# A change to a kernel

A Trainium2 kernel in raw Bass. Each change is traced through the code before it is run; then its result is given, and at the end why.

## The inputs

From the reference program:

~~~python
kernel_name = 'mk_decoder_preln_d1_seqx_r4_12dfd0'
~~~

The reference program's inputs, by name, type and shape:

~~~text
x: float32 [8, 256, 256]
ctx_1024: float32 [8, 256, 256]
mask_BxSxS2_bk1: bool [8, 256, 256]
L0_attn_W_K: float32 [16, 64, 256]
L0_attn_W_Q: float32 [16, 64, 256]
L0_attn_W_V: float32 [16, 64, 256]
L0_attn_W_O: float32 [256, 1024]
L0_xattn_wq: float32 [256, 256]
L0_xattn_bq: float32 [256]
L0_xattn_wk: float32 [256, 256]
L0_xattn_bk: float32 [256]
L0_xattn_wv: float32 [256, 256]
L0_xattn_bv: float32 [256]
L0_xattn_wo: float32 [256, 256]
L0_xattn_bo: float32 [256]
L0_ffn_router_w: float32 [8, 256]
L0_ffn_router_b: float32 [8]
L0_ffn_w1: float32 [8, 2048, 256]
L0_ffn_b1: float32 [8, 2048]
L0_ffn_w2: float32 [8, 256, 1024]
L0_ffn_b2: float32 [8, 256]
~~~

## The kernel

This version passes the check below. Parts that the changes do not touch are left out, as marked.

~~~python
from contextlib import ExitStack
import concourse.bass as bass
from concourse import mybir
F32 = mybir.dt.float32
BF16 = mybir.dt.bfloat16
I32 = mybir.dt.int32
U8 = mybir.dt.uint8
ALU = mybir.AluOpType
ACT = mybir.ActivationFunctionType
AX_X = mybir.AxisListType.X
P = 128
B, S, D = 8, 256, 256
T = S // P
KT = D // P
H, DH = 16, 64
PAIRS = H // 2
CDH = D // H
HPC = P // CDH
GROUP = 4
E, HID = 8, 1024
TOK = B * S
EPS = 1e-5
BIG = 1e30
XBIG = 1e20
REGION = TOK + P
NTILE = 2 * TOK // P + E - 1
NTAB = NTILE + 1
PAIRED = (NTILE - 3) // 2
L1_ORDER = (0, 2, 1, 3)
ROW = D + E + 1
U = 2 * H
S_RING, P_RING = 3, 8
T_RING = 4
QK_FILLS, FILLS = 8, 12
FILL_BANK = (3, 4, 5, 0, 1, 2, 3, 5, 0, 1, 3, 5)
ROUTER_AT = {0: (0, 1), 1: (2,), 2: (3,), 7: (4, 5), 8: (6, 7), 9: (8, 9), 10: (10, 11), 11: (12, 13),
             12: (14, 15, 16), 14: (17, 18), 15: (19, 20), 16: (21, 22), 17: (23, 24), 18: (25, 26, 27)}
ROUTER_STEPS = 28
RSTD_AT, TURN_AT, EVAC_AT, LOGITS_AT, EXP_AT, RANK_AT = 0, 4, 4, 6, 13, 15
LAG_T, LAG_V = 3, 5
class Signal:
    def __init__(self, sem, per, off=0):
        self.sem, self.per, self.off = sem, per, off
    def at(self, b, n):
        return b * self.per + (n + self.off)
def build(nc, x, ctx_t, mask, wq, wk, wv, wo, cwq, cwk, cwv, cwo, cbq, cbk, cbv, cbo,
          rw, rb, w1, b1, w2, b2, out):
    stack = ExitStack()
    with stack:
        def sb(name, shape, dt=F32):
            return stack.enter_context(nc.sbuf_tensor(name, shape, dt))
        def sig(name, per, off=0):
            return Signal(stack.enter_context(nc.semaphore(name)), per, off)
        bank = [stack.enter_context(nc.psum_tensor(f"bank{i}", [P, 512], F32)) for i in range(8)]
        dispatched = nc.dram_tensor("dispatched", [E * REGION + P, ROW], F32).ap()
        w_qkv = sb("w_qkv", [P, 3, KT, H * DH])
# ... lines 57 to 66 left out
        before = sb("before", [P, P], BF16)
        ones = sb("ones", [P, P], BF16)
        neg_half = sb("neg_half", [P, T])
        rev = sb("rev", [P, T, E])
        region0 = sb("region0", [P, T, E])
        token = sb("token", [P, T], I32)
        pad_rows = sb("pad_rows", [P, ROW])
        x_in = sb("x_in", [P, T, D])
        x_norm = sb("x_norm", [P, T, D])
        x_norm_T = sb("x_norm_T", [P, KT, S])
        ctxT_in = sb("ctxT_in", [P, KT, S])
        mask_in = sb("mask_in", [P, T, S], U8)
        cmask = sb("cmask", [P, T, S])
        xn = sb("xn", [P, T, D])
        xnT = sb("xnT", [P, KT, S])
        q_pad = sb("q_pad", [P, PAIRS, 2, S])
        k_T = sb("k_T", [P, PAIRS, S])
        v_sb = sb("v_sb", [P, T, H * DH])
        z_T = sb("z_T", [P, PAIRS, S])
        x1 = sb("x1", [P, T, D])
        cq_T = sb("cq_T", [P, KT, S])
        cq_pad = sb("cq_pad", [P, KT, HPC, S])
# ... lines 89 to 110 left out
        v2 = sb("v2", [P, T])
        mi = sb("mi", [P, T])
        e2 = sb("e2", [P, T])
        pw1 = sb("pw1", [P, T])
        pw2 = sb("pw2", [P, T])
        run = sb("run", [P, E])
        rank = sb("rank", [P, T, E])
        slotf = sb("slotf", [P, 2, T])
        slot_i = sb("slot_i", [P, 2, T], I32)
        w1_ring = sb("w1_ring", [P, 2, KT * 2 * HID])
        w2_ring = sb("w2_ring", [P, 2, (HID // P) * D])
        b2_ring = sb("b2_ring", [P, 2, D])
        prob = w1_ring[:, 1, :].rearrange("p (k n) -> p k n", n=512)
        prob_T = w2_ring[:, 1, :].rearrange("p (k n) -> p k n", n=512)
        b1_ring = cq_pad[:].rearrange("p k h s -> p (k h s)").rearrange("p (r n) -> p r n", r=2)
        arena = w_qkv[:].rearrange("p a k n -> p (a k n)")
        hb = [arena[:, 2048 * i:2048 * (i + 1)] for i in range(2)]
        hsil = arena[:, 4096:5120]
        xe_T = [arena[:, 5120 + 256 * i:5376 + 256 * i] for i in range(2)]
        arena2 = q_pad[:].rearrange("p a k n -> p (a k n)")
        hid = [arena2[:, 1024 * i:1024 * (i + 1)] for i in range(2)]
        hid_T = arena2[:, 2048:3072]
        y1 = arena2[:, 3072:3328]
        y2 = [arena2[:, 3328 + 256 * i:3584 + 256 * i] for i in range(2)]
        xe = [buf[:].rearrange("p a b -> p (a b)")[:, 0:ROW] for buf in (ctxT_in, x_in)]
        tails = x_norm_T[:].rearrange("p a b -> p (a b)")[:, 0:NTAB * (E + 1)].rearrange("p (j e) -> p j e", j=NTAB)
        ids = sb("ids", [P, 1], I32)
        cnt_i = sb("cnt_i", [1, E], I32)
        til_i = sb("til_i", [1, E], I32)
        til_f = sb("til_f", [1, E])
        one8 = sb("one8", [1, E])
        cum_f = sb("cum_f", [1, E])
        cum_i = sb("cum_i", [1, E], I32)
        jj = sb("jj", [1, NTAB])
        ge, get_ = (v_sb[0:1, i, 0:NTAB * E].rearrange("p (j e) -> p j e", j=NTAB) for i in range(2))
        ef = sb("ef", [1, NTAB])
        fin_t = sb("fin_t", [1, NTAB])
        lt8 = sb("lt8", [1, NTAB])
        loc = sb("loc", [1, NTAB])
        e7 = sb("e7", [1, NTAB])
        rowf = sb("rowf", [1, NTAB])
        tile_e = sb("tile_e", [1, NTAB], I32)
        tile_slot = sb("tile_slot", [1, NTAB], I32)
        tile_row = sb("tile_row", [1, NTAB], I32)
        qk_in = sig("qk_in", 0)
        v_in = sig("v_in", 0)
        w_in = sig("w_in", 0)
        ident_ready = sig("ident_ready", 0)
        q_zeroed = sig("q_zeroed", 0)
        consts = sig("consts", 0)
        passed = sig("passed", 0)
        x_loaded = sig("x_loaded", 16)
        x_norm_loaded = sig("x_norm_loaded", 16)
        ctx_loaded = sig("ctx_loaded", 16)
        mask_loaded = sig("mask_loaded", 16)
        ln_chain = [sig(f"ln{i}_chain", 2) for i in (1, 2, 3)]
        var_ready = [sig(f"var{i}_ready", 1) for i in (1, 2, 3)]
        rstd_ready = [sig(f"rstd{i}_ready", 1) for i in (1, 2, 3)]
        xn_ready = [sig(f"xn{i}_ready", 1) for i in (1, 2, 3)]
        turned = [sig(f"turned{i}", 1) for i in (1, 2, 3)] + [sig("ctx_turned", 1)]
        xnT_ready = [sig(f"xn{i}T_ready", 1) for i in (1, 2, 3)] + [sig("ctxT_ready", 1)]
        fill_done = sig("fill_done", FILLS)
        q_evac = sig("q_evac", 8)
        kv_evac = sig("kv_evac", 8)
        scores_ready = sig("scores_ready", U)
        masked_ready = sig("masked_ready", U, 3)
        exp_ready = sig("exp_ready", U)
        recip_ready = sig("recip_ready", H)
        norm_ready = sig("norm_ready", H)
        pt_ready = sig("pt_ready", U, P_RING)
        pt_evac_act = sig("pt_evac_act", U // 4, 4)
        pt_evac_dve = sig("pt_evac_dve", U - U // 4, 4)
        pv_done = sig("pv_done", U, T_RING)
        o_evac = sig("o_evac", PAIRS + H // GROUP, 2)
        attn_out = sig("attn_out", 1)
# ... lines 186 to 213 left out
        table_chain = stack.enter_context(nc.semaphore("table_chain"))
        pads_done = sig("pads_done", 0)
        w_loaded = sig("w_loaded", 48)
# ... lines 217 to 232 left out
        NW = 12
        def evacs(u):
            return (u + 1) // 4, u + 1 - (u + 1) // 4
        def wait_evac(eng, b, u):
            if u % 4 == 3:
                eng.wait_ge(pt_evac_act.sem, pt_evac_act.at(b, evacs(u)[0]))
            else:
                eng.wait_ge(pt_evac_dve.sem, pt_evac_dve.at(b, evacs(u)[1]))
        def blocks(u):
            return 3 if u < H else 4
        def before_ring(u, ring):
            return u - ring + 1 if u % H >= ring else u - u % H
        def fill_bank(n):
            return bank[FILL_BANK[n]]
        block = stack.enter_context(nc.Block())
        @block.sync
        def _(sp):
            sp.sem_inc(x2_free.sem, 1)
            sp.dma_start(x_norm[:], x[0]).then_inc(x_norm_loaded.sem, 16)
            sp.dma_start(w_qkv[:, 0], wq).then_inc(qk_in.sem, 16)
            sp.dma_start(w_qkv[:, 1], wk).then_inc(qk_in.sem, 16)
            sp.dma_start(w_qkv[:, 2], wv).then_inc(v_in.sem, 16)
            sp.dma_start(wo_sb[:], wo).then_inc(w_in.sem, 16)
            for i, w in enumerate((cwq, cwk, cwv, cwo)):
# ... lines 257 to 265 left out
            sp.dma_start(dispatched[E * REGION:E * REGION + P, :], pad_rows[:]).then_inc(pads_done.sem, 16)
            def load_w(e):
                slot = e % 2
                sp.dma_start(w1_ring[:, bass.ds(slot, 1), :], w1[bass.ds(e, 1)].rearrange("e p n -> p e n")).then_inc(w_loaded.sem, 16)
                sp.dma_start(w2_ring[:, bass.ds(slot, 1), :], w2[bass.ds(e, 1)].rearrange("e p n -> p e n")).then_inc(w_loaded.sem, 16)
                sp.dma_start(b2_ring[:, bass.ds(slot, 1), :],
                             b2[bass.ds(e, 1), :].rearrange("e n -> () e n").broadcast_to((P, 1, D))).then_inc(w_loaded.sem, 16)
            def load_b1(e):
                sp.dma_start(b1_ring[:, bass.ds(e % 2, 1), :],
                             b1[bass.ds(e, 1), :].rearrange("e n -> () e n").broadcast_to((P, 1, 2 * HID))).then_inc(b1_loaded.sem, 16)
            def came(e):
                sp.wait_ge(w_loaded.sem, w_loaded.at(e, 48))
                sp.sem_inc(passed.sem, 1)
                sp.wait_ge(b1_loaded.sem, b1_loaded.at(e, 16))
                sp.sem_inc(passed.sem, 1)
            sp.dma_start(x_in[:], x[0]).then_inc(x_loaded.sem, 16)
            sp.dma_start(ctxT_in[:], ctx_t[0]).then_inc(ctx_loaded.sem, 16)
            sp.dma_start(mask_in[:], mask[0]).then_inc(mask_loaded.sem, 16)
            load_w(0)
            def batch(b, last=False):
                if not last:
                    sp.wait_ge(turned[0].sem, turned[0].at(b, 1))
                    sp.dma_start(x_norm[:], x[b + 1]).then_inc(x_norm_loaded.sem, 16)
                    sp.wait_ge(x1_done.sem, x1_done.at(b, 1))
                    sp.dma_start(x_in[:], x[b + 1]).then_inc(x_loaded.sem, 16)
                    sp.wait_ge(ckv_done.sem, ckv_done.at(b, 2))
                    sp.dma_start(ctxT_in[:], ctx_t[b + 1]).then_inc(ctx_loaded.sem, 16)
                sp.wait_ge(cq_evac.sem, cq_evac.at(b, 2))
                for h8 in range(HPC):
                    r = slice(h8 * CDH, (h8 + 1) * CDH)
                    sp.dma_start(cq_pad[r, :, h8, :], cq_T[r, :, :]).then_inc(cq_spread.sem, 16)
                if not last:
                    sp.wait_ge(cmask_ready.sem, cmask_ready.at(b, 1))
                    sp.dma_start(mask_in[:], mask[b + 1]).then_inc(mask_loaded.sem, 16)
                sp.wait_ge(x2_ready.sem, x2_ready.at(b, 1))
                sp.dma_start(out[bass.ds(b * S, S), :].rearrange("(t p) d -> p t d", p=P), x2[:]).then_inc(x2_stored.sem, 16)
                sp.wait_ge(x2_stored.sem, x2_stored.at(b, 16))
                sp.sem_inc(x2_free.sem, 1)
            with sp.Fori(0, B - 1) as b:
                batch(b)
            batch(B - 1, last=True)
            load_b1(0)
            sp.wait_ge(tables.sem, 1)
            with sp.Fori(0, E // 2) as e:
                n = sp.value_load(cnt_i[0:1, bass.ds(e, 1)], min_val=0, max_val=TOK)
                sp.dma_start(dispatched[bass.ds(e * REGION + n, P), :], pad_rows[:]).then_inc(pads_done.sem, 16)
            came(0)
            sp.wait_ge(xt_ready.sem, 1)
            load_w(1)
            load_b1(1)
            sp.wait_ge(tables.sem, 2)
            with sp.Fori(2, E) as e:
                n = sp.value_load(cum_i[0:1, bass.ds(e - 2, 1)], min_val=0, max_val=NTILE)
                sp.wait_ge(y1_ready.sem, n + 1)
# ... lines 320 to 324 left out
        def _(pool):
# ... lines 326 to 329 left out
            g.affine_select(out=ident[:], in_=ident[:], compare_op=ALU.not_equal, fill=1.0, base=0,
                            pattern=[[-1, P]], channel_multiplier=1).then_inc(ident_ready.sem, 1)
            g.memset(q_pad[:], 0.0).then_inc(q_zeroed.sem, 1)
            def rsqrt(b, n):
                pool.wait_ge(var_ready[n - 1].sem, var_ready[n - 1].at(b, 1))
                g.tensor_tensor(rstd[:], ve[:], neg_half[:], ALU.pow).then_inc(rstd_ready[n - 1].sem, 1)
# ... lines 336 to 363 left out
            def scatter(b):
                pool.wait_ge(rows_ready.sem, rows_ready.at(b, 1))
                pool.wait_ge(slots_ready.sem, slots_ready.at(b, 1))
                pool.sem_inc(passed.sem, 1)
                for k in range(2):
                    for t in range(T):
                        g.indirect_dma_start(dispatched[:, :], bass.IndirectOffsetOnAxis(ap=slot_i[:, k, t:t + 1], axis=0),
                                             rows[:, t, :], None).then_inc(scattered.sem, 16)
            def batch(b, first=False, last=False):
                for h in range(H):
                    k = h % P_RING
                    pool.wait_ge(recip_ready.sem, recip_ready.at(b, h + 1))
                    for t, cols in enumerate((slice(0, P), slice(P, 3 * P))):
                        ins = g.tensor_tensor(prob[:, k, cols], prob[:, k, cols],
                                              recip[:, k, t:t + 1].broadcast_to((P, (t + 1) * P)), ALU.mult)
                    ins.then_inc(norm_ready.sem, 1)
                    if h == RSTD_AT and not first:
                        rsqrt(b - 1, 3)
                if not last:
                    rsqrt(b + 1, 1)
                if not first:
                    scatter(b - 1)
                rsqrt(b, 2)
                pool.wait_ge(xn_ready[1].sem, xn_ready[1].at(b, 1))
                for t in range(T):
                    ins = g.tensor_tensor(x1[:, t], x1[:, t], cbo_sb[:], ALU.add)
                ins.then_inc(x1b_done.sem, 1)
                pool.wait_ge(mask_loaded.sem, mask_loaded.at(b, 16))
                pool.sem_inc(passed.sem, 1)
                g.tensor_scalar(cmask[:], mask_in[:], XBIG, None, ALU.mult).then_inc(cmask_ready.sem, 1)
                if not first:
                    pool.wait_ge(scattered.sem, scattered.at(b - 1, 64))
                    pool.sem_inc(rows_free.sem, 1)
# ... lines 397 to 404 left out
            def copy_tail(i, c):
                pool.wait_ge(xe_loaded[c % 2].sem, xe_loaded[c % 2].at(i, 16 * (c // 2 + 1)))
                g.tensor_copy(tails[:, bass.ds(i * 2 + c, 1), :].rearrange("p o n -> p (o n)").bitcast(I32),
                              xe[c % 2][:, D:ROW].bitcast(I32)).then_inc(tail_copied.sem, 1)
            def add_out(j, p, first=False):
# ... lines 410 to 412 left out
                pool.wait_ge(tail_copied.sem, tail_copied.at(j, 1))
                g.tensor_copy(ids[:], tails[:, bass.ds(j, 1), E:E + 1].rearrange("p o n -> p (o n)").bitcast(I32)).then_inc(ids_ready.sem, 1)
                pool.wait_ge(y2_ready.sem, y2_ready.at(j, 1))
                pool.sem_inc(passed.sem, 1)
# ... lines 417 to 423 left out
            add_out(0, 0, first=True)
            with pool.Fori(0, PAIRED) as i:
                copy_tail(i, 3)
                add_out(i * 2 + 1, 1)
# ... lines 428 to 430 left out
            add_out(NTILE - 1, 0)
            pool.wait_ge(added.sem, 16 * NTILE)
        @block.scalar
        def _(act):
            a = nc.scalar
            act.sem_inc(o_evac.sem, 2)
            act.sem_inc(pt_evac_act.sem, 4)
            def evac_xnT(b, n, src):
                act.wait_ge(turned[n - 1].sem, turned[n - 1].at(b, 1))
                dst = x_norm_T if n == 1 else xnT
                a.copy(dst[:].rearrange("p k s -> p (k s)"), src[:]).then_inc(xnT_ready[n - 1].sem, 1)
            def evac_q(b, f):
                act.wait_ge(fill_done.sem, fill_done.at(b, 2 * f + 1))
                src = fill_bank(2 * f)[:].rearrange("p (c s) -> p c s", c=2)
                for par in range(2):
                    r = slice(64 * par, 64 * par + 64)
                    a.mul(q_pad[r, 2 * f:2 * f + 2, par, :], src[r], -float(DH) ** -0.5).then_inc(q_evac.sem, 1)
            def exps(b, u):
                k = u % H % P_RING
                act.wait_ge(masked_ready.sem, masked_ready.at(b, u + 1))
                w = P if u < H else S
                for t in range(T):
                    lo = t * w
                    hi = lo + w if u >= H else (t + 1) * (t + 2) // 2 * P
                    pr = prob[:, k, lo:hi]
                    if u < H:
                        ins = a.activation(pr, pr, ACT.Exp, bias=nmax[:, k, t:t + 1], scale=-1.0,
# ... lines 458 to 461 left out
            def evac_pt(b, u):
                n = blocks(u) * P
                act.wait_ge(pt_ready.sem, pt_ready.at(b, u + 1))
                act.wait_ge(pv_done.sem, pv_done.at(b, before_ring(u, T_RING)))
                a.copy(prob_T[:, u % H % T_RING, 0:n], bank[4 + u % 2][:, 0:n]).then_inc(pt_evac_act.sem, 1)
            def heads(b, u0, router=False):
                for s in range(u0, u0 + H + LAG_V + 1):
                    if s < u0 + H:
                        exps(b, s)
                    if router and s == EVAC_AT:
                        evac_xnT(b - 1, 3, bank[3])
                    if router and s == EXP_AT:
                        exp_difference(b - 1)
                    u = s - LAG_T
                    if u0 <= u < u0 + H and u % 4 == 3:
                        evac_pt(b, u)
                    u = s - LAG_V - 1
                    if u >= u0 and u0 < H and u % 2 == 1:
                        act.wait_ge(pv_done.sem, pv_done.at(b, u + 1))
                        j = u // 2
                        a.copy(z_T[:, j], bank[6 + j % 2][:, 0:S]).then_inc(o_evac.sem, 1)
                    if u >= u0 and u0 >= H and u % GROUP == GROUP - 1:
                        act.wait_ge(pv_done.sem, pv_done.at(b, u + 1))
                        j = PAIRS + (u - H) // GROUP
                        a.copy(o_T[:, j - PAIRS], bank[6 + j % 2][:, 0:S]).then_inc(o_evac.sem, 1)
            def exp_difference(b):
                act.wait_ge(d_ready.sem, d_ready.at(b, 1))
                a.activation(e2[:], v2[:], ACT.Exp).then_inc(e2_ready.sem, 1)
            def batch(b, first=False, last=False):
                heads(b, 0, router=not first)
                if not last:
                    evac_xnT(b + 1, 1, bank[6])
                for m in range(KT):
                    act.wait_ge(ckv_done.sem, ckv_done.at(b, 1))
                    a.activation(ck_T[:, m], bank[1][:, m * S:(m + 1) * S], ACT.Identity,
                                 bias=cbk_sb[:, m:m + 1]).then_inc(ck_evac.sem, 1)
                if not last:
                    evac_q(b + 1, 0)
                evac_xnT(b, 2, bank[7])
                if not last:
                    for f in range(1, 4):
                        evac_q(b + 1, f)
                heads(b, H)
                evac_xnT(b, 4, bank[7])
            evac_xnT(0, 1, bank[7])
            act.wait_ge(q_zeroed.sem, 1)
            for f in range(4):
                evac_q(0, f)
            act.wait_ge(w_in.sem, 16 * NW)
            act.wait_ge(consts.sem, 17)
            batch(0, first=True)
            with act.Fori(1, B - 1) as b:
                batch(b)
            batch(B - 1, last=True)
            evac_xnT(B - 1, 3, bank[3])
            exp_difference(B - 1)
            act.wait_ge(tables.sem, 1)
            with act.Fori(E // 2, E) as e:
                n = act.value_load(cnt_i[0:1, bass.ds(e, 1)], min_val=0, max_val=TOK)
                act.dma_start(dispatched[bass.ds(e * REGION + n, P), :], pad_rows[:]).then_inc(pads_done.sem, 16)
            act.wait_ge(tables.sem, 2)
            act.wait_ge(pads_done.sem, 16 * (E + 1))
# ... lines 524 to 527 left out
            def load_tile(i, c):
                j, p = i * 2 + c, c % 2
                r = act.value_load(tile_row[0:1, bass.ds(j, 1)], min_val=0, max_val=E * REGION)
                act.dma_start(xe[p], dispatched[bass.ds(r, P), :]).then_inc(xe_loaded[p].sem, 16)
            def front(j, p):
                act.wait_ge(xt_ready.sem, xt_ready.at(j, 1))
                act.wait_ge(l1_ready.sem, l1_ready.at(j, -4))
                a.copy(xe_T[p], bank[6][:, 0:KT * P]).then_inc(xt_evac.sem, 1)
            def silu(j, p, half):
                act.wait_ge(hb_ready.sem, hb_ready.at(j, 2 * half + 1))
                act.wait_ge(hid_ready.sem, hid_ready.at(j, -2 + half + 1))
                cols = slice(half * 512, (half + 1) * 512)
                a.activation(hsil[:, cols], hb[p][:, cols], ACT.Silu).then_inc(sil_ready.sem, 1)
            def back(j):
                act.wait_ge(tile_done.sem, tile_done.at(j, 0))
                for c in range(2):
                    act.wait_ge(ht_ready.sem, ht_ready.at(j, c + 1))
                    a.copy(hid_T[:, c * 512:(c + 1) * 512], bank[4 + c][:]).then_inc(ht_evac.sem, 1)
            def scale_y(j, p):
                e = act.value_load(tile_e[0:1, bass.ds(j, 1)], min_val=0, max_val=E - 1)
                act.wait_ge(y1_ready.sem, y1_ready.at(j, 1))
                act.wait_ge(tail_copied.sem, tail_copied.at(j, 1))
                act.wait_ge(ids_ready.sem, ids_ready.at(j, 0))
                w = x_norm_T[:].rearrange("p a b -> p (a b)")[:, bass.ds(j * (E + 1) + e, 1)]
                a.mul(y2[p], y1, w).then_inc(y2_ready.sem, 1)
            def step(i, c, next_=True, load=True):
                j, p = i * 2 + c, c % 2
                back(j - 1)
                silu(j, p, 0)
                if next_:
                    front(j + 1, 1 - p)
                silu(j, p, 1)
                if load:
                    act.wait_ge(tail_copied.sem, tail_copied.at(j, 2))
                    load_tile(i, c + 3)
                scale_y(j - 1, 1 - p)
# ... lines 564 to 582 left out
        def _(dve):
# ... lines 584 to 587 left out
            dve.sem_inc(rank_used.sem, 1)
            def stats(b, n, src):
                for t in range(T):
                    ins = v.bn_stats(st[:, t], src[:, t])
                ins.then_inc(ln_chain[n - 1].sem, 1)
            def aggregate(b, n):
                dve.wait_ge(ln_chain[n - 1].sem, ln_chain[n - 1].at(b, 1))
                dve.sem_inc(passed.sem, 1)
                for t in range(T):
                    ins = v.bn_aggr(mv[:, t], st[:, t])
                ins.then_inc(ln_chain[n - 1].sem, 1)
            def variance(b, n):
                dve.wait_ge(ln_chain[n - 1].sem, ln_chain[n - 1].at(b, 2))
                v.tensor_scalar(ve[:], mv[:, :, 1], EPS, None, ALU.add).then_inc(var_ready[n - 1].sem, 1)
            def normalise(b, n, src, dst):
                dve.wait_ge(rstd_ready[n - 1].sem, rstd_ready[n - 1].at(b, 1))
                for t in range(T):
                    ins = v.tensor_scalar(dst[:, t, 0:D], src[:, t], mv[:, t, 0:1], rstd[:, t:t + 1],
                                          ALU.subtract, ALU.mult)
                ins.then_inc(xn_ready[n - 1].sem, 1)
            def norm(b, n, src, dst):
                stats(b, n, src)
                aggregate(b, n)
                variance(b, n)
                normalise(b, n, src, dst)
            def evac_k(b, f):
                dve.wait_ge(fill_done.sem, fill_done.at(b, 2 * f + 2))
                v.tensor_copy(k_T[:, 2 * f:2 * f + 2].rearrange("p c s -> p (c s)"),
                              fill_bank(2 * f + 1)[:]).then_inc(kv_evac.sem, 1)
            def evac_v(b, f):
                t, half = divmod(f, 2)
                dve.wait_ge(fill_done.sem, fill_done.at(b, QK_FILLS + f + 1))
                v.tensor_copy(v_sb[:, t, half * 512:(half + 1) * 512], fill_bank(QK_FILLS + f)[:]).then_inc(kv_evac.sem, 1)
            def mask_max(b, u):
                k = u % H % P_RING
                dve.wait_ge(pt_ready.sem, pt_ready.at(b, before_ring(u, P_RING)))
                dve.wait_ge(scores_ready.sem, scores_ready.at(b, u + 1))
                dve.sem_inc(passed.sem, 1)
                for t in range(T):
                    if u < H:
                        cols, m = (slice(0, P), slice(P, 3 * P))[t], causal
                        ma = m[:, cols]
                    else:
                        cols = slice(t * S, (t + 1) * S)
                        ma = cmask[:, t]
# ... lines 633 to 635 left out
            def spread(c):
                return c[:].rearrange("p (t e) -> p t e", e=1).broadcast_to((P, T, E))
            def router(b, k):
# ... lines 639 to 679 left out
                elif k == 16:
                    v.tensor_tensor(hot[:], oh1[:], oh2[:], ALU.add).then_inc(hot_ready.sem, 1)
                    v.tensor_tensor(v2[:], v2[:], v1[:], ALU.subtract).then_inc(d_ready.sem, 1)
                    dve.sem_inc(rc.sem, 1)
                elif k == 17:
# ... lines 685 to 716 left out
            def heads(b, u0, with_router=False, last=False):
                for s in range(u0, u0 + H + LAG_T):
                    steps = ROUTER_AT.get(s, ()) if with_router else ()
                    if s < u0 + H:
                        mask_max(b, s)
                    if s == 2:
                        evac_v(b, 3)
                    if u0 == H and s == H + 2 and not last:
                        evac_k(b + 1, 3)
                    for k in steps[:1]:
                        router(b - 1, k)
                    h = s - 1
                    if u0 == 0 and 0 <= h < H:
                        k = h % H % P_RING
                        dve.wait_ge(exp_ready.sem, exp_ready.at(b, h + 1))
                        v.reciprocal(recip[:, k], psum_[:, k]).then_inc(recip_ready.sem, 1)
                    u = s - LAG_T
                    if u0 <= u < u0 + H and u % 4 != 3:
                        n = blocks(u) * P
                        dve.wait_ge(pt_ready.sem, pt_ready.at(b, u + 1))
                        dve.wait_ge(pv_done.sem, pv_done.at(b, before_ring(u, T_RING)))
                        v.tensor_copy(prob_T[:, u % H % T_RING, 0:n], bank[4 + u % 2][:, 0:n]).then_inc(pt_evac_dve.sem, 1)
                    for k in steps[1:]:
                        router(b - 1, k)
            def batch(b, first=False, last=False):
                heads(b, 0, with_router=not first)
                if not last:
                    dve.wait_ge(x_norm_loaded.sem, x_norm_loaded.at(b + 1, 16))
                    dve.sem_inc(passed.sem, 1)
                    norm(b + 1, 1, x_norm, x_norm)
                dve.wait_ge(x_loaded.sem, x_loaded.at(b, 16))
                dve.wait_ge(attn_out.sem, attn_out.at(b, 1))
                v.tensor_tensor(x1[:].rearrange("p t d -> p (t d)"), bank[0][:],
                                x_in[:].rearrange("p t d -> p (t d)"), ALU.add).then_inc(x1_done.sem, 1)
                dve.wait_ge(x1_done.sem, x1_done.at(b, 1))
                dve.sem_inc(passed.sem, 1)
                norm(b, 2, x1, xn)
                dve.wait_ge(ckv_done.sem, ckv_done.at(b, 2))
                for t in range(T):
                    v.tensor_tensor(cv_sb[:, t, :, 0:CDH],
                                    bank[2][:, t * D:(t + 1) * D].rearrange("p (h c) -> p h c", c=CDH),
                                    cbv_sb[:].rearrange("p (h c) -> p h c", c=CDH), ALU.add).then_inc(cv_evac.sem, 1)
                if not last:
                    evac_k(b + 1, 0)
                dve.wait_ge(cq_done.sem, cq_done.at(b, 1))
                for m in range(KT):
                    v.tensor_scalar(cq_T[:, m], bank[0][:, m * S:(m + 1) * S], cbq_sb[:, m:m + 1],
                                    -float(CDH) ** -0.5, ALU.add, ALU.mult).then_inc(cq_evac.sem, 1)
                if not last:
                    for f in range(1, 3):
                        evac_k(b + 1, f)
                dve.wait_ge(cmask_ready.sem, cmask_ready.at(b, 1))
                heads(b, H, last=last)
                if not last:
                    evac_v(b + 1, 0)
                for t in range(T):
                    dve.wait_ge(ctx_tr.sem, ctx_tr.at(b, t + 1))
                    o = bank[4 + t][:].rearrange("p (h c) -> p h c", c=32)
                    v.reciprocal(crec[:, t], o[:, :, CDH]).then_inc(crec_ready.sem, 1)
                for t in range(T):
                    dve.wait_ge(crec_ready.sem, crec_ready.at(b, t + 1))
                    o = bank[4 + t][:].rearrange("p (h c) -> p h c", c=32)
                    rc = crec[:, t].rearrange("p (h c) -> p h c", c=1).broadcast_to((P, H, CDH))
                    ins = v.tensor_tensor(ctx_sb[:, t], o[:, :, 0:CDH], rc, ALU.mult)
                ins.then_inc(ctx_ready.sem, 1)
                if not last:
                    evac_v(b + 1, 1)
                    evac_v(b + 1, 2)
                dve.wait_ge(cx_out.sem, cx_out.at(b, 1))
                dve.wait_ge(x1b_done.sem, x1b_done.at(b, 1))
                dve.wait_ge(x2_free.sem, x2_free.at(b, 0))
                v.tensor_tensor(x2[:].rearrange("p t d -> p (t d)"), bank[6][:],
                                x1[:].rearrange("p t d -> p (t d)"), ALU.add).then_inc(x2_ready.sem, 1)
                dve.wait_ge(x2_ready.sem, x2_ready.at(b, 1))
                dve.sem_inc(passed.sem, 1)
            dve.wait_ge(x_norm_loaded.sem, x_norm_loaded.at(0, 16))
            norm(0, 1, x_norm, x_norm)
            for f in range(4):
                evac_k(0, f)
            for f in range(3):
                evac_v(0, f)
            dve.wait_ge(w_in.sem, 16 * NW)
            dve.wait_ge(consts.sem, 17)
            batch(0, first=True)
            with dve.Fori(1, B - 1) as b:
                batch(b)
            batch(B - 1, last=True)
# ... lines 804 to 806 left out
            def step(ins):
                ins.then_inc(table_chain, 1)
                dve.wait_ge(table_chain, next(table_steps))
# ... lines 810 to 837 left out
            def hidden(j, p):
# ... lines 839 to 843 left out
                for n, c in enumerate(L1_ORDER):
# ... lines 845 to 848 left out
                    if n % 2 == 1:
                        half = n // 2
                        dve.wait_ge(hb_ready.sem, hb_ready.at(j, n + 1))
                        dve.wait_ge(sil_ready.sem, sil_ready.at(j, half + 1))
                        cols = slice(half * 512, (half + 1) * 512)
                        v.tensor_tensor(hid[p][:, cols], hsil[:, cols], hb[p][:, HID + half * 512:HID + (half + 1) * 512],
                                        ALU.mult).then_inc(hid_ready.sem, 1)
            def bias_y(j):
                slot = dve.value_load(tile_slot[0:1, bass.ds(j, 1)], min_val=0, max_val=1)
                dve.wait_ge(tile_done.sem, tile_done.at(j, 1))
                dve.wait_ge(y2_ready.sem, y2_ready.at(j, 0))
                v.tensor_tensor(y1, bank[7][:, 0:D], b2_ring[:, bass.ds(slot, 1), :].rearrange("p o n -> p (o n)"),
                                ALU.add).then_inc(y1_ready.sem, 1)
# ... lines 862 to 869 left out
        def _(pe):
# ... lines 871 to 873 left out
            pe.sem_inc(tile_done.sem, 1)
            def turn(b, n, src, dst):
                for k in range(KT):
                    for t in range(T):
                        ins = t_.transpose(dst[:, k * S + t * P:k * S + (t + 1) * P], src[:, t, k * P:(k + 1) * P], ident[:])
                ins.then_inc(turned[n - 1].sem, 1)
            def fill(b, n):
                if n >= 6:
                    o = max(m for m in range(n) if FILL_BANK[m] == FILL_BANK[n])
                    if o % 2 == 0:
                        pe.wait_ge(q_evac.sem, q_evac.at(b, o + 2))
                    else:
                        pe.wait_ge(kv_evac.sem, kv_evac.at(b, (o + 1) // 2))
                bk = fill_bank(n)
                if n < QK_FILLS:
                    f, which = n // 2, n % 2
                    for c in range(2):
                        for k in range(KT):
                            ins = t_.matmul(bk[:, c * S:(c + 1) * S], w_qkv[:, which, k, (2 * f + c) * P:(2 * f + c + 1) * P],
                                            x_norm_T[:, k, :], start=k == 0, stop=k == KT - 1)
                else:
                    t, half = divmod(n - QK_FILLS, 2)
                    for k in range(KT):
                        ins = t_.matmul(bk[:], x_norm_T[:, k, t * P:(t + 1) * P], w_qkv[:, 2, k, half * 512:(half + 1) * 512],
                                        start=k == 0, stop=k == KT - 1)
                ins.then_inc(fill_done.sem, 1)
            def scores(b, u):
                bk = bank[u % H % S_RING]
                pe.wait_ge(masked_ready.sem, masked_ready.at(b, before_ring(u, S_RING)))
                if u < H:
                    m, par = divmod(u, 2)
                    t_.matmul(bk[:, 0:P], q_pad[:, m, par, 0:P], k_T[:, m, 0:P], start=True, stop=True)
                    t_.matmul(bk[:, P:3 * P], q_pad[:, m, par, P:S], k_T[:, m, :], start=True, stop=True).then_inc(scores_ready.sem, 1)
                else:
                    m, h8 = divmod(u - H, HPC)
                    for t in range(T):
                        ins = t_.matmul(bk[:, t * S:(t + 1) * S], cq_pad[:, m, h8, t * P:(t + 1) * P], ck_T[:, m, :], start=True, stop=True)
                    ins.then_inc(scores_ready.sem, 1)
            def probs_T(b, u):
# ... lines 913 to 943 left out
            def router_turn(b):
                pe.wait_ge(xn_ready[2].sem, xn_ready[2].at(b, 1))
                turn(b, 3, rows[:, :, 0:D], bank[3])
            def router_logits(b):
                pe.wait_ge(xnT_ready[2].sem, xnT_ready[2].at(b, 1))
                for t in range(T):
                    for k in range(KT):
                        ins = t_.matmul(bank[3][:, t * E:(t + 1) * E], xnT[:, k, t * P:(t + 1) * P], rw_sb[:, k, :],
                                        start=k == 0, stop=k == KT - 1)
                ins.then_inc(logits.sem, 1)
            def router_rank(b):
                pe.wait_ge(hot_ready.sem, hot_ready.at(b, 1))
                hot2 = hot[:].rearrange("p t e -> p (t e)")
                t_.matmul(bank[3][:, 2 * T * E:3 * T * E], before[:], hot2, start=True, stop=True)
                t_.matmul(bank[3][:, 3 * T * E:4 * T * E], ones[:], hot2, start=True, stop=True).then_inc(rank_ready.sem, 1)
            def heads(b, u0, router=False, last=False):
                for s in range(u0, u0 + H + LAG_V):
                    if s < u0 + H:
                        scores(b, s)
                    if s == 1:
                        fill(b, 11)
                    if u0 == H and s == H + 1 and not last:
                        fill(b + 1, 7)
                    if s == LAG_T:
                        pe.wait_ge(kv_evac.sem, kv_evac.at(b, 8))
                    if u0 == H and s == H + LAG_T and not last:
                        pe.wait_ge(kv_evac.sem, kv_evac.at(b + 1, 4))
                    if router and s == TURN_AT:
                        router_turn(b - 1)
                    if router and s == LOGITS_AT:
                        router_logits(b - 1)
                    if router and s == RANK_AT:
                        router_rank(b - 1)
                    if u0 <= s - LAG_T < u0 + H:
                        probs_T(b, s - LAG_T)
                    if u0 <= s - LAG_V < u0 + H and (s - LAG_V) % 2 == 1:
                        times_v(b, s - LAG_V)
            def batch(b, first=False, last=False):
# ... lines 982 to 985 left out
                for t in range(T):
                    for m in range(PAIRS):
                        if t == 0 and m % (PAIRS - 1) == 0:
                            pe.wait_ge(o_evac.sem, o_evac.at(b, PAIRS - 1 if m == 0 else PAIRS))
                        ins = t_.matmul(bank[0][:, t * D:(t + 1) * D], z_T[:, m, t * P:(t + 1) * P], wo_sb[:, m, :],
                                        start=m == 0, stop=m == PAIRS - 1)
                ins.then_inc(attn_out.sem, 1)
                if not last:
                    pe.wait_ge(xn_ready[0].sem, xn_ready[0].at(b + 1, 1))
                    turn(b + 1, 1, x_norm, bank[6])
                pe.wait_ge(ctx_loaded.sem, ctx_loaded.at(b, 16))
                for m in range(KT):
                    for k in range(KT):
                        ins = t_.matmul(bank[1][:, m * S:(m + 1) * S], cw[:, 1, k, m * P:(m + 1) * P], ctxT_in[:, k, :],
                                        start=k == 0, stop=k == KT - 1)
                ins.then_inc(ckv_done.sem, 1)
                for t in range(T):
                    for k in range(KT):
                        ins = t_.matmul(bank[2][:, t * D:(t + 1) * D], ctxT_in[:, k, t * P:(t + 1) * P], cw[:, 2, k, :],
                                        start=k == 0, stop=k == KT - 1)
                ins.then_inc(ckv_done.sem, 1)
                if not last:
                    pe.wait_ge(xnT_ready[0].sem, xnT_ready[0].at(b + 1, 1))
                    pe.wait_ge(rank_used.sem, rank_used.at(b, 0))
                    fill(b + 1, 0)
                pe.wait_ge(xn_ready[1].sem, xn_ready[1].at(b, 1))
                turn(b, 2, xn, bank[7])
                if not last:
                    fill(b + 1, 1)
                pe.wait_ge(xnT_ready[1].sem, xnT_ready[1].at(b, 1))
                for m in range(KT):
                    for k in range(KT):
                        ins = t_.matmul(bank[0][:, m * S:(m + 1) * S], cw[:, 0, k, m * P:(m + 1) * P], xnT[:, k, :],
                                        start=k == 0, stop=k == KT - 1)
                ins.then_inc(cq_done.sem, 1)
                if not last:
                    fill(b + 1, 2)
                pe.wait_ge(cq_evac.sem, cq_evac.at(b, 2))
# ... lines 1024 to 1036 left out
                for t in range(T):
                    for g in range(H // GROUP):
                        ins = t_.transpose(bank[4 + t][:, g * P:(g + 1) * P], o_T[:, g, t * P:(t + 1) * P], ident[:])
                    ins.then_inc(ctx_tr.sem, 1)
                if not last:
                    fill(b + 1, 9)
                pe.wait_ge(ctx_ready.sem, ctx_ready.at(b, 1))
                turn(b, 4, ctx_sb[:].rearrange("p t h c -> p t (h c)"), bank[7])
                if not last:
                    fill(b + 1, 10)
                pe.wait_ge(xnT_ready[3].sem, xnT_ready[3].at(b, 1))
                for t in range(T):
                    for k in range(KT):
                        ins = t_.matmul(bank[6][:, t * D:(t + 1) * D], xnT[:, k, t * P:(t + 1) * P], cw[:, 3, k, :],
                                        start=k == 0, stop=k == KT - 1)
                ins.then_inc(cx_out.sem, 1)
            pe.wait_ge(ident_ready.sem, 3)
            pe.wait_ge(xn_ready[0].sem, xn_ready[0].at(0, 1))
            turn(0, 1, x_norm, bank[7])
            pe.wait_ge(xnT_ready[0].sem, xnT_ready[0].at(0, 1))
            pe.wait_ge(qk_in.sem, 32)
            for n in range(QK_FILLS):
                fill(0, n)
            pe.wait_ge(v_in.sem, 16)
            for n in range(QK_FILLS, FILLS - 1):
                fill(0, n)
            pe.wait_ge(w_in.sem, 16 * NW)
            pe.wait_ge(consts.sem, 17)
            batch(0, first=True)
            with pe.Fori(1, B - 1) as b:
                batch(b)
            batch(B - 1, last=True)
            router_turn(B - 1)
# ... lines 1070 to 1074 left out
            def turn_x(i, c):
                j, p = i * 2 + c, c % 2
                pe.wait_ge(xe_loaded[p].sem, xe_loaded[p].at(i, 16 * (c // 2 + 1)))
                pe.wait_ge(xt_evac.sem, xt_evac.at(j, 0))
                for k in range(KT):
                    ins = t_.transpose(bank[6][:, k * P:(k + 1) * P], xe[p][:, k * P:(k + 1) * P], ident[:])
                ins.then_inc(xt_ready.sem, 1)
            def layer1(j, p, slot, n):
                c = L1_ORDER[n]
                pe.wait_ge(hb_ready.sem, hb_ready.at(j, -4 + n + 1))
                for k in range(KT):
                    ins = t_.matmul(bank[c][:], xe_T[p][:, k * P:(k + 1) * P],
                                    w1_ring[:, bass.ds(slot, 1), k * 2 * HID + c * 512:k * 2 * HID + (c + 1) * 512].rearrange("p o n -> p (o n)"),
                                    start=k == 0, stop=k == KT - 1)
                ins.then_inc(l1_ready.sem, 1)
# ... lines 1090 to 1107 left out
            def step(i, c, prev=True, next_=True):
                j, p = i * 2 + c, c % 2
                e = pe.value_load(tile_e[0:1, bass.ds(j, 1)], min_val=0, max_val=E - 1)
                slot = pe.value_load(tile_slot[0:1, bass.ds(j, 1)], min_val=0, max_val=1)
                pe.wait_ge(w_loaded.sem, w_loaded.at(e, 48))
                pe.wait_ge(xt_evac.sem, xt_evac.at(j, 1))
                layer1(j, p, slot, 0)
                if prev:
                    turn_h(j - 1, 1 - p)
                layer1(j, p, slot, 1)
                if next_:
                    turn_x(i, c + 1)
                layer1(j, p, slot, 2)
                layer1(j, p, slot, 3)
                if prev:
                    layer2(j - 1)
# ... lines 1124 to 1132 left out
def kernel(**inputs):
# ... lines 1134 to 1138 left out
    def by_rows(w, lead=()):
        *_, r, n = w.shape
        w = w.reshape(*w.shape[:-2], r // 128, 128, n)
        return _np.ascontiguousarray(_np.swapaxes(w, -3, -2))
# ... lines 1143 to 1166 left out
    args = [nc.dram_tensor(f"in_{n}_dram", v.shape, _mybir.dt.from_np(v.dtype), kind="ExternalInput").ap()
            for n, v in arrays.items()]
    out = nc.dram_tensor("out_0_dram", (TOK + P, D), F32, kind="ExternalOutput").ap()
# ... lines 1170 to 1173 left out
~~~

## The check

Each version is built for the chip and then run in the instruction-level simulator with its race detector on. The run must end, and the outputs must be finite and agree with the reference within bounds. A version can fail by a data race, a semaphore race, a deadlock, NaN or inf, wrong values, a read of memory that it has not written, or a refusal by the build. The simulator fills memory that was never written with NaN and refuses most reads of bytes that still belong to an earlier tile. The race detector takes semaphore waits and drains, with what follows from them, as order. Queue order serves between TensorE's matmuls and transposes, except in the row-tile case below; on another engine it does not order a compute instruction's write after an earlier compute instruction's read, whatever the distance. It also counts as data races, when nothing orders them, two engines on one PSUM bank and 32-partition quadrant, reads included; two matmuls from different row tiles of one tiling mode into one bank and quadrant; and two Pool instructions in which different Q7 cores both read or both write the same 16 partitions, the cores being counted from each operand's start partition. A wait on an engine's compute instruction covers its earlier compute instructions. Most reads of SBUF or PSUM bytes last written under another tensor's name are refused, padding included.

## Change 1, to the kernel above

~~~diff
--- before.py
+++ after.py
@@ -2,6 +2,7 @@
 import concourse.bass as bass
 from concourse import mybir
 F32 = mybir.dt.float32
+F32R = mybir.dt.float32r
 BF16 = mybir.dt.bfloat16
 I32 = mybir.dt.int32
 U8 = mybir.dt.uint8
@@ -28,8 +29,9 @@
 PAIRED = (NTILE - 3) // 2
 L1_ORDER = (0, 2, 1, 3)
 ROW = D + E + 1
+PARTS = ((0, 0), (0, 1), (1, 0))
 U = 2 * H
-S_RING, P_RING = 3, 8
+S_RING, P_RING = 3, 4
 T_RING = 4
 QK_FILLS, FILLS = 8, 12
 FILL_BANK = (3, 4, 5, 0, 1, 2, 3, 5, 0, 1, 3, 5)
@@ -73,7 +75,7 @@
         pad_rows = sb("pad_rows", [P, ROW])
         x_in = sb("x_in", [P, T, D])
         x_norm = sb("x_norm", [P, T, D])
-        x_norm_T = sb("x_norm_T", [P, KT, S])
+        x_norm_T = sb("x_norm_T", [P, 2, KT, S], F32R)
         ctxT_in = sb("ctxT_in", [P, KT, S])
         mask_in = sb("mask_in", [P, T, S], U8)
         cmask = sb("cmask", [P, T, S])
@@ -117,23 +119,25 @@
         rank = sb("rank", [P, T, E])
         slotf = sb("slotf", [P, 2, T])
         slot_i = sb("slot_i", [P, 2, T], I32)
+        b2_ring = sb("b2_ring", [P, 2, D])
+        with ExitStack() as attention:
+            w_split, prob, prob_T = (attention.enter_context(nc.sbuf_tensor(name, shape, dt)) for name, shape, dt in (
+                ("w_split", [P, 2, 3, KT * H * DH], F32R),
+                ("prob", [P, P_RING, 512], F32), ("prob_T", [P, T_RING, 512], F32)))
         w1_ring = sb("w1_ring", [P, 2, KT * 2 * HID])
         w2_ring = sb("w2_ring", [P, 2, (HID // P) * D])
-        b2_ring = sb("b2_ring", [P, 2, D])
-        prob = w1_ring[:, 1, :].rearrange("p (k n) -> p k n", n=512)
-        prob_T = w2_ring[:, 1, :].rearrange("p (k n) -> p k n", n=512)
+        arena2 = sb("arena2", [P, 4096])
         b1_ring = cq_pad[:].rearrange("p k h s -> p (k h s)").rearrange("p (r n) -> p r n", r=2)
         arena = w_qkv[:].rearrange("p a k n -> p (a k n)")
         hb = [arena[:, 2048 * i:2048 * (i + 1)] for i in range(2)]
         hsil = arena[:, 4096:5120]
         xe_T = [arena[:, 5120 + 256 * i:5376 + 256 * i] for i in range(2)]
-        arena2 = q_pad[:].rearrange("p a k n -> p (a k n)")
         hid = [arena2[:, 1024 * i:1024 * (i + 1)] for i in range(2)]
         hid_T = arena2[:, 2048:3072]
         y1 = arena2[:, 3072:3328]
         y2 = [arena2[:, 3328 + 256 * i:3584 + 256 * i] for i in range(2)]
         xe = [buf[:].rearrange("p a b -> p (a b)")[:, 0:ROW] for buf in (ctxT_in, x_in)]
-        tails = x_norm_T[:].rearrange("p a b -> p (a b)")[:, 0:NTAB * (E + 1)].rearrange("p (j e) -> p j e", j=NTAB)
+        tails = xnT[:].rearrange("p a b -> p (a b)")[:, 0:NTAB * (E + 1)].rearrange("p (j e) -> p j e", j=NTAB)
         ids = sb("ids", [P, 1], I32)
         cnt_i = sb("cnt_i", [1, E], I32)
         til_i = sb("til_i", [1, E], I32)
@@ -157,6 +161,8 @@
         w_in = sig("w_in", 0)
         ident_ready = sig("ident_ready", 0)
         q_zeroed = sig("q_zeroed", 0)
+        w_high = sig("w_high", 0)
+        w_low = sig("w_low", 0)
         consts = sig("consts", 0)
         passed = sig("passed", 0)
         x_loaded = sig("x_loaded", 16)
@@ -169,6 +175,7 @@
         xn_ready = [sig(f"xn{i}_ready", 1) for i in (1, 2, 3)]
         turned = [sig(f"turned{i}", 1) for i in (1, 2, 3)] + [sig("ctx_turned", 1)]
         xnT_ready = [sig(f"xn{i}T_ready", 1) for i in (1, 2, 3)] + [sig("ctxT_ready", 1)]
+        x_norm_low = sig("x_norm_low", 1)
         fill_done = sig("fill_done", FILLS)
         q_evac = sig("q_evac", 8)
         kv_evac = sig("kv_evac", 8)
@@ -281,7 +288,6 @@
             sp.dma_start(x_in[:], x[0]).then_inc(x_loaded.sem, 16)
             sp.dma_start(ctxT_in[:], ctx_t[0]).then_inc(ctx_loaded.sem, 16)
             sp.dma_start(mask_in[:], mask[0]).then_inc(mask_loaded.sem, 16)
-            load_w(0)
             def batch(b, last=False):
                 if not last:
                     sp.wait_ge(turned[0].sem, turned[0].at(b, 1))
@@ -297,6 +303,8 @@
                 if not last:
                     sp.wait_ge(cmask_ready.sem, cmask_ready.at(b, 1))
                     sp.dma_start(mask_in[:], mask[b + 1]).then_inc(mask_loaded.sem, 16)
+                else:
+                    load_w(0)
                 sp.wait_ge(x2_ready.sem, x2_ready.at(b, 1))
                 sp.dma_start(out[bass.ds(b * S, S), :].rearrange("(t p) d -> p t d", p=P), x2[:]).then_inc(x2_stored.sem, 16)
                 sp.wait_ge(x2_stored.sem, x2_stored.at(b, 16))
@@ -437,8 +445,8 @@
             act.sem_inc(pt_evac_act.sem, 4)
             def evac_xnT(b, n, src):
                 act.wait_ge(turned[n - 1].sem, turned[n - 1].at(b, 1))
-                dst = x_norm_T if n == 1 else xnT
-                a.copy(dst[:].rearrange("p k s -> p (k s)"), src[:]).then_inc(xnT_ready[n - 1].sem, 1)
+                dst = x_norm_T[:, 0] if n == 1 else xnT[:]
+                a.copy(dst.rearrange("p k s -> p (k s)"), src[:]).then_inc(xnT_ready[n - 1].sem, 1)
             def evac_q(b, f):
                 act.wait_ge(fill_done.sem, fill_done.at(b, 2 * f + 1))
                 src = fill_bank(2 * f)[:].rearrange("p (c s) -> p c s", c=2)
@@ -503,7 +511,14 @@
                         evac_q(b + 1, f)
                 heads(b, H)
                 evac_xnT(b, 4, bank[7])
+            def split_high(i):
+                a.copy(w_split[:, 0, i], w_qkv[:, i].rearrange("p k n -> p (k n)")).then_inc(w_high.sem, 1)
+            act.wait_ge(qk_in.sem, 32)
+            split_high(0)
+            split_high(1)
             evac_xnT(0, 1, bank[7])
+            act.wait_ge(v_in.sem, 16)
+            split_high(2)
             act.wait_ge(q_zeroed.sem, 1)
             for f in range(4):
                 evac_q(0, f)
@@ -548,7 +563,7 @@
                 act.wait_ge(y1_ready.sem, y1_ready.at(j, 1))
                 act.wait_ge(tail_copied.sem, tail_copied.at(j, 1))
                 act.wait_ge(ids_ready.sem, ids_ready.at(j, 0))
-                w = x_norm_T[:].rearrange("p a b -> p (a b)")[:, bass.ds(j * (E + 1) + e, 1)]
+                w = xnT[:].rearrange("p a b -> p (a b)")[:, bass.ds(j * (E + 1) + e, 1)]
                 a.mul(y2[p], y1, w).then_inc(y2_ready.sem, 1)
             def step(i, c, next_=True, load=True):
                 j, p = i * 2 + c, c % 2
@@ -610,6 +625,14 @@
                 aggregate(b, n)
                 variance(b, n)
                 normalise(b, n, src, dst)
+            def low_x(b, src):
+                dve.wait_ge(xnT_ready[0].sem, xnT_ready[0].at(b, 1))
+                v.tensor_tensor(x_norm_T[:, 1].rearrange("p k s -> p (k s)"), src[:],
+                                x_norm_T[:, 0].rearrange("p k s -> p (k s)").bitcast(F32), ALU.subtract).then_inc(x_norm_low.sem, 1)
+            def split_low(i):
+                dve.wait_ge(w_high.sem, i + 1)
+                v.tensor_tensor(w_split[:, 1, i], w_qkv[:, i].rearrange("p k n -> p (k n)"),
+                                w_split[:, 0, i].bitcast(F32), ALU.subtract).then_inc(w_low.sem, 1)
             def evac_k(b, f):
                 dve.wait_ge(fill_done.sem, fill_done.at(b, 2 * f + 2))
                 v.tensor_copy(k_T[:, 2 * f:2 * f + 2].rearrange("p c s -> p (c s)"),
@@ -750,7 +773,12 @@
                                 x_in[:].rearrange("p t d -> p (t d)"), ALU.add).then_inc(x1_done.sem, 1)
                 dve.wait_ge(x1_done.sem, x1_done.at(b, 1))
                 dve.sem_inc(passed.sem, 1)
-                norm(b, 2, x1, xn)
+                stats(b, 2, x1)
+                aggregate(b, 2)
+                variance(b, 2)
+                if not last:
+                    low_x(b + 1, bank[6])
+                normalise(b, 2, x1, xn)
                 dve.wait_ge(ckv_done.sem, ckv_done.at(b, 2))
                 for t in range(T):
                     v.tensor_tensor(cv_sb[:, t, :, 0:CDH],
@@ -791,6 +819,10 @@
                 dve.sem_inc(passed.sem, 1)
             dve.wait_ge(x_norm_loaded.sem, x_norm_loaded.at(0, 16))
             norm(0, 1, x_norm, x_norm)
+            split_low(0)
+            split_low(1)
+            low_x(0, bank[7])
+            split_low(2)
             for f in range(4):
                 evac_k(0, f)
             for f in range(3):
@@ -889,13 +921,17 @@
                     f, which = n // 2, n % 2
                     for c in range(2):
                         for k in range(KT):
-                            ins = t_.matmul(bk[:, c * S:(c + 1) * S], w_qkv[:, which, k, (2 * f + c) * P:(2 * f + c + 1) * P],
-                                            x_norm_T[:, k, :], start=k == 0, stop=k == KT - 1)
+                            for w_part, x_part in PARTS:
+                                at = k * H * DH + (2 * f + c) * P
+                                ins = t_.matmul(bk[:, c * S:(c + 1) * S], w_split[:, w_part, which, at:at + P], x_norm_T[:, x_part, k, :],
+                                                start=k == 0 and w_part == x_part, stop=k == KT - 1 and w_part == 1)
                 else:
                     t, half = divmod(n - QK_FILLS, 2)
                     for k in range(KT):
-                        ins = t_.matmul(bk[:], x_norm_T[:, k, t * P:(t + 1) * P], w_qkv[:, 2, k, half * 512:(half + 1) * 512],
-                                        start=k == 0, stop=k == KT - 1)
+                        for x_part, w_part in PARTS:
+                            at = k * H * DH + half * 512
+                            ins = t_.matmul(bk[:], x_norm_T[:, x_part, k, t * P:(t + 1) * P], w_split[:, w_part, 2, at:at + 512],
+                                            start=k == 0 and w_part == x_part, stop=k == KT - 1 and x_part == 1)
                 ins.then_inc(fill_done.sem, 1)
             def scores(b, u):
                 bk = bank[u % H % S_RING]
@@ -1005,7 +1041,7 @@
                                         start=k == 0, stop=k == KT - 1)
                 ins.then_inc(ckv_done.sem, 1)
                 if not last:
-                    pe.wait_ge(xnT_ready[0].sem, xnT_ready[0].at(b + 1, 1))
+                    pe.wait_ge(x_norm_low.sem, x_norm_low.at(b + 1, 1))
                     pe.wait_ge(rank_used.sem, rank_used.at(b, 0))
                     fill(b + 1, 0)
                 pe.wait_ge(xn_ready[1].sem, xn_ready[1].at(b, 1))
@@ -1053,11 +1089,11 @@
             pe.wait_ge(ident_ready.sem, 3)
             pe.wait_ge(xn_ready[0].sem, xn_ready[0].at(0, 1))
             turn(0, 1, x_norm, bank[7])
-            pe.wait_ge(xnT_ready[0].sem, xnT_ready[0].at(0, 1))
-            pe.wait_ge(qk_in.sem, 32)
+            pe.wait_ge(x_norm_low.sem, x_norm_low.at(0, 1))
+            pe.wait_ge(w_low.sem, 2)
             for n in range(QK_FILLS):
                 fill(0, n)
-            pe.wait_ge(v_in.sem, 16)
+            pe.wait_ge(w_low.sem, 3)
             for n in range(QK_FILLS, FILLS - 1):
                 fill(0, n)
             pe.wait_ge(w_in.sem, 16 * NW)
~~~

### Trace

**Step 1. Hunks in order.**
- `F32R` and `PARTS` are new. `P_RING` goes 8 to 4 (the `prob` ring and the offset of `pt_ready`).
- `x_norm_T` becomes `[P, 2, KT, S]` F32R.
- `w_split`, `prob`, `prob_T` live in an inner ExitStack that closes. `w1_ring`, `w2_ring` and a new `arena2` follow it, and `b2_ring` moves ahead. `arena2` leaves `q_pad`, and `tails` moves to `xnT`.
- New semaphores: `w_high`, `w_low`, `x_norm_low`.
- SP: `load_w(0)` moves into the last batch.
- Act: `evac_xnT` writes `x_norm_T[:, 0]`; `split_high` is added; `scale_y` reads `xnT`.
- DVE: `low_x` and `split_low` are added, with `norm(b, 2, ...)` opened up around `low_x`.
- PE: `fill` does three products per k; its waits become `x_norm_low` and `w_low`.

**Step 2. Overlay sizes.** Per partition, `w_split` is 2·3·2048·4 = 49152 B, `prob` is 4·512·4 = 8192 and `prob_T` is 8192: 65536 in all. Over it, `w1_ring` is 32768, `w2_ring` 16384 and `arena2` 16384: also 65536. So the two weight rings cover `w_split` exactly, `hid` covers `prob`, and `hid_T`, `y1`, `y2` lie on `prob_T`. Net growth is 16384 + 2048 B less whatever the halved ring saves. Tensor lines 57 to 66 and 89 to 110 are left out, so the SBUF total cannot be formed; the printed tensors put it high, so a space refusal stays a residual risk.

**Step 3. Does `load_w(0)` overwrite `w_split` while it is in use?** It writes bytes 0 to 16384 and 32768 to 40960. The last reader is `fill(B-1, 11)`, in PE `heads(b, 0)` at s=1. In the last batch no `cmask_ready` wait precedes the load, but `sp.wait_ge(cq_evac.sem, cq_evac.at(b, 2))` does. `cq_evac` is a DVE increment, later on that queue than `evac_v(b, 3)`, which waited `fill_done` for all 12 fills. A wait on a compute instruction covers its engine's earlier compute instructions, so PE is finished. DVE's `split_low` is earlier on DVE, and Act's `split_high` is behind `w_high`, which DVE awaited. Ordered. `load_w(1)` comes later, after `xt_ready`.

**Step 4. Does `arena2` collide with `prob` or `prob_T`?** DVE writes `hid` after `sil_ready`, and Act reached that after all its `exps`. PE's `l1_ready`/`xt_ready` chain comes after its last transposes and value products, and Pool's multiplies feed PE through `norm_ready`. Act writes `hid_T` after `ht_ready` from PE. All attention users are behind these waits, and the MoE writes each piece before reading it under `arena2`. `turn_h` and `layer2` are partly left out.

**Step 5. P_RING = 4.** `before_ring(u, 4)`: u=0..3 gives 0, u=4 gives 1, u=15 gives 12, u=16..19 gives 16, u=20 gives 17. So `mask_max(4)` waits until unit 0 has been transposed out of slot 0: the right reuse. `recip[:, 0]` is rewritten for h=4 at s=5, after that wait, and unit 0's transposes followed Pool's multiply. The initial increment of `pt_ready` is not among the printed lines; `sig("pt_ready", U, P_RING)` names the constant, and no verdict rests on the unseen line.

Can it deadlock? `mask_max(s)` needs `probs_T(s-4)`, which PE issues at its step s-1 after `scores(s-1)`; that needs masked unit s-4. The transposes need the reciprocal of s-4, which DVE makes at step s-3. The router entries on PE at s=4, 6 and 15 wait for `xn_ready` (its normalise line is unseen, but falls by `ROUTER_AT` before s=7), for Act's evacuation at s=4, and for `hot_ready`, made at DVE s=12. For s=7, DVE needs PE step 6, which needs Act's s=4, which needs `mask_max(4)`, which needs PE step 3. No cycle appears in the printed lines.

**Step 6. Start-up.** Act waits `qk_in` 32, does two splits, then evacuates bank 7, then waits `v_in` 16 for the third. DVE runs `norm(0, 1)`, `split_low(0)` at `w_high` 1, `split_low(1)` at 2, `low_x(0)` at `xnT_ready` 1, `split_low(2)` at 3. PE turns after `xn_ready`, then waits `x_norm_low` 1, `w_low` 2, and later 3. Act's `xnT_ready` needs only PE's turn, so no cycle forms. The removed PE waits on `qk_in` and `v_in` are covered through Act and DVE, and DVE's own read of `w_qkv` is covered by `w_high`.

**Step 7. `low_x` in a batch.** For b=0 it waits `xnT_ready[0].at(1, 1)` = 2. Act gives that after `heads(0, 0)` and PE's turn into bank 6, which needs `xn_ready[0]` from the `norm(b + 1, 1, ...)` earlier on DVE. PE then waits `x_norm_low.at(1, 1)` = 2, the second increment. For b=6 the values are 8, and b=7 has none. No cycle.

Is bank 6 read by two engines at once? DVE reads only after Act's copy has finished. PE's next write to bank 6 comes after its `x_norm_low` wait. Bank 7 at the start is closed by the same wait. That respects the Trainium skill's PSUM page, which counts read against read on one bank and quadrant as a collision.

Writing `x_norm_T[:, 1]` against PE's reads in `fill(b, 11)`: DVE passed `evac_v(b, 3)` earlier, so the reads are done. Act's write of part 0 is behind `turned`, queued on PE after that fill. `ve`, `mv` and `rstd` are untouched by `low_x`.

**Step 8. Operands and arithmetic.** `low_x` has one PSUM input and one SBUF input, within the Vector limit of one tensor from PSUM. Both `split_low` inputs start at partition 0. Shapes are [P, 2048] and [P, 512] throughout. Matmul operands are F32R on both sides, written by Act or DVE as F32R, and the output is an fp32 bank of at most 512 columns.

Flags: start falls on (0,0) at k=0 only, and stop on (1,0), the last of `PARTS`, at k=1, in both branches. The second c opens its group after the first has closed, so clearing the bank's bits loses nothing. The column `k * H * DH + (2 * f + c) * P` reaches at most 1024 + 896 + 128 = 2048.

High·high, high·low and low·high are kept; low·low is dropped, a small term if the F32R write rounds. The Trainium skill does not state that rounding, so router top-2 selection keeps a small numerical risk.

**Step 9. `tails` in `xnT`.** 40·9 = 360 of 512 floats. The last reader of `xnT` as activations is the logits matmul for B-1. Pool's tail copies wait on `xe_loaded`, whose DMAs Act issues after `tables`, which needs those logits. `scale_y` reads the same flat offsets under `xnT`, so name and place agree.

**Step 10. Weighing.** No fault was found. The riskiest new access is `load_w(0)` over `w_split`, closed by `sp.wait_ge(cq_evac.sem, cq_evac.at(b, 2))`. Residual doubts are the SBUF total, the unseen `pt_ready` seed and the F32R rounding. The forecast is a pass.

Verdict before the run: it passes the check (chance of passing: 77 in 100).

### Result

The version passed the check.

## Why change 1 passed

A near version failed with a data race:

~~~text
RaceCondition: Single-core race (core 0)
WRITE(prob) without proper synchronization with prior op WRITE(b2_ring) that updates w_loaded to 48, but this WRITE only waited on w_loaded >= 0. The prior op is SDMA packets on HWDGE queue of SP (qSPDynamicHW) engines 0,1,2,3,4,5,6,7,8,9,10,11,12,13,14,15 (#121 on engine 0).
Prior Instruction I-135 :  SP DMACopy out=[dt.float32@b2_ring_set:[[512, 128], [1, 256]]] in=[dt.float32@in_b2_dram_set:[[0, 128], [1, 256]]] queue=qSPDynamicHW mode=Copy oob_is_err=True cce_op=AluOpType.bypass single_packet=False ant_dge_precooked=True  update:S[w_loaded]+=16
[cut]
~~~

From that version to this one:

~~~diff
--- before.py
+++ after.py
@@ -120,4 +120,5 @@
         slotf = sb("slotf", [P, 2, T])
         slot_i = sb("slot_i", [P, 2, T], I32)
+        b2_ring = sb("b2_ring", [P, 2, D])
         with ExitStack() as attention:
             w_split, prob, prob_T = (attention.enter_context(nc.sbuf_tensor(name, shape, dt)) for name, shape, dt in (
@@ -126,5 +127,4 @@
         w1_ring = sb("w1_ring", [P, 2, KT * 2 * HID])
         w2_ring = sb("w2_ring", [P, 2, (HID // P) * D])
-        b2_ring = sb("b2_ring", [P, 2, D])
         arena2 = sb("arena2", [P, 4096])
         b1_ring = cq_pad[:].rearrange("p k h s -> p (k h s)").rearrange("p (r n) -> p r n", r=2)
~~~

Change 1 reuses closed attention buffers, so the weak point is a prefetch into bytes still in use. In declaration order, each partition holds `w_split` (49152 B), `prob` (8192 B) and `prob_T` (8192 B). Over them lie `w1_ring` (32768 B), `w2_ring` (16384 B) and `arena2` (16384 B). The two rings end exactly where `prob` begins.

`load_w(0)` runs in the last batch after `sp.wait_ge(cq_evac.sem, cq_evac.at(b, 2))`. That DVE increment follows `evac_v(b, 3)`, so the last read of `w_split` is over. Cross attention is not: `heads(b, H)` still uses `prob`. The early load is safe only because all three of its targets miss `prob`, and `b2_ring` does so because it is declared before the `attention` stack.

In the near version `b2_ring` stood after `w2_ring`, so its 2048 B covered `prob` slot 0. The message shows a 256-column SP DMA into `b2_ring` raising `w_loaded` to 48, then a `WRITE(prob)` that waited only for `w_loaded >= 0`. The DMA is the `b2_ring` load of `load_w(0)`; the prob writer is cut off, likely the masking or exp of `heads(b, H)`. The deciding rule, unordered writes to the same bytes, comes from the message; the overlap comes from the code.

On a chip. No chip run of this version is shown, and a pass in the simulator leaves that open.

The trace in hindsight. The forecast was right. Step 2's sum, with the two rings equal to `w_split`, and step 3's `cq_evac` argument decide it. Step 3 lists only "bytes 0 to 16384 and 32768 to 40960" for `load_w(0)`; it leaves out the third DMA, into `b2_ring`, and never says why that buffer moved, which is the fault of the near version. Steps 4 and 5 leaned in part on left-out lines, and said so for `turn_h`, `layer2` and the `pt_ready` seed. The pass settles for the simulator the space total, that seed, and the effect of F32R rounding on this check's inputs.

To carry over. When a closed buffer's bytes are reused by tensors declared after it, lay out both sets in bytes and check every DMA of an early load, the small ones too, against each old buffer's last use.
